# A change to a kernel

A Trainium2 kernel in raw Bass. Each change is traced through the code before it is run; then its result is given, and at the end why.

## The inputs

From the reference program:

~~~python
kernel_name = 'mk_sandwich_d2_jaxref_r8_a190e8'
~~~

The reference program's inputs, by name, type and shape:

~~~text
L0_attn_x: float32 [4, 1024, 128]
L0_attn_norm_w: float32 [128]
L0_attn_norm_b: float32 [128]
L0_attn_qkv_w: float32 [384, 128]
L0_attn_qkv_b: float32 [384]
L0_attn_proj_w: float32 [128, 128]
L0_attn_proj_b: float32 [128]
L0_ffn_w_up: float32 [512, 128]
L0_ffn_w_down: float32 [128, 512]
L1_attn_Wq: float32 [128, 128]
L1_attn_bq: float32 [128]
L1_attn_Wk: float32 [128, 128]
L1_attn_bk: float32 [128]
L1_attn_Wv: float32 [128, 128]
L1_attn_bv: float32 [128]
L1_attn_Wo: float32 [128, 128]
L1_attn_bo: float32 [128]
L1_ffn_Wg: float32 [128, 24]
L1_ffn_W1: float32 [24, 128, 512]
L1_ffn_b1: float32 [24, 512]
L1_ffn_W2: float32 [24, 512, 128]
L1_ffn_b2: float32 [24, 128]
L1_ffn_ln_hid_w: float32 [4, 512]
L1_ffn_ln_hid_b: float32 [4, 512]
L1_ffn_ln_out_w: float32 [128]
L1_ffn_ln_out_b: float32 [128]
~~~

## The kernel

This version passes the check below. Parts that the changes do not touch are left out, as marked.

~~~python
from contextlib import ExitStack
import numpy as np
import concourse.bass as bass
from concourse import mybir
F32 = mybir.dt.float32
BF16 = mybir.dt.bfloat16
I32 = mybir.dt.int32
ALU = mybir.AluOpType
ACT = mybir.ActivationFunctionType
AX = mybir.AxisListType
P = 128
B, L, D = 4, 1024, 128
T = B * L // P
TB = L // P
FF = 512
FC = FF // P
# ... lines 17 to 74 left out
def first_layers(nc, R, A, S):
    with ExitStack() as ctx:
# ... lines 77 to 101 left out
        up, dn, pk = sb("a_up", [P, FF]), sb("a_dn", [P, FF]), sb("a_pk", [P, FF])
# ... lines 103 to 122 left out
        H = sb("f_h", [P, 2, FC, CH])
        SQ = sb("f_sq", [P, 3, FC, CH])
# ... lines 125 to 128 left out
        n_var, n_std, n_scale, n_z, n_z_pool, n_mm1 = (sem("n_" + n) for n in ("var", "std", "scale", "z", "z_pool", "mm1"))
# ... lines 130 to 148 left out
        def _(act):
# ... lines 150 to 153 left out
            act.dma_start(up[:], A["w_up"]).then_inc(w_in, 16)
# ... lines 155 to 168 left out
            def std(b):
                tb = slice(b * TB, (b + 1) * TB)
                act.wait_ge(var_done, B + b + 1)
                nc.scalar.activation(r1[:, tb], v128[:, tb], ACT.Sqrt, bias=R["c_eps"],
                                     scale=1.0 / D).then_inc(std_done, 1)
            def normed(b):
                act.wait_ge(nmr_done, b + 1)
                for t in range(b * TB, (b + 1) * TB):
                    y = nc.scalar.activation(Y[:, t, :], Y[:, t, :], ACT.Identity, bias=nmr[:, t:t + 1],
                                             scale=r1[:, t:t + 1])
                y.then_inc(y_done, 1)
# ... lines 180 to 223 left out
            std(0)
            normed(0)
            std(1)
            normed(1)
            std(2)
            f_std(0)
            normed(2)
            f_zt(0)
            f_std(1)
            for k in range(NCH):
                if k + 1 < NCH and k != 1:
                    f_zt(k + 1)
                if k >= 2:
                    act.wait_ge(down_mm, k - 1)
                    act.wait_ge(sq_done, FC * (k - 1))
                for f in range(FC):
                    act.wait_ge(up_mm, FC * k + f + 1)
                    nc.scalar.activation(H[:, k % 2, f, :], pF[f % 2][:], ACT.Gelu).then_inc(h_done, 1)
                if k == 1:
                    std(3)
# ... lines 244 to 266 left out
        def _(pool):
# ... lines 268 to 289 left out
            for k in range(NCH - 1):
                pool.wait_ge(sq_done, FC * (k + 1))
# ... lines 292 to 312 left out
        def _(v):
            c = Chain(v, vs)
            def fold_weights():
# ... lines 316 to 318 left out
                c.mark(nc.vector.tensor_reduce(ab[:, 0:1], up[:], AX.X, ALU.add, apply_absolute_value=True))
# ... lines 320 to 345 left out
            def normed(b):
                tb = slice(b * TB, (b + 1) * TB)
                v.wait_ge(std_done, b + 1)
                c.mark(nc.vector.reciprocal(r2[:, tb], r2[:, tb]))
                nc.vector.reciprocal(r1[:, tb], r1[:, tb]).then_inc(r_ready, 1)
                c.wait()
                for t in range(b * TB, (b + 1) * TB):
                    z = nc.vector.tensor_scalar(Z[:, t, 0:D], X[:, t, :], mean[:, t:t + 1], r2[:, t:t + 1],
                                                ALU.subtract, ALU.mult)
                    if t % TB == TB - 1:
                        z.then_inc(z_done, 1)
# ... lines 357 to 404 left out
            def squares(k):
                for f in range(FC):
                    v.wait_ge(h_done, FC * k + f + 1)
# ... lines 408 to 449 left out
            def added(b, count=TB):
                tb = slice(b * TB, b * TB + count)
                v.wait_ge(u_done, b + 1)
                c.run(nc.vector.tensor_tensor(X[:, tb, :], X[:, tb, :], f_Z[:, tb, :], ALU.add))
            def square_sums(k):
                v.wait_ge(sq_done, FC * (k + 1))
# ... lines 456 to 468 left out
            for b in range(B):
# ... lines 470 to 472 left out
                normed(b)
# ... lines 474 to 477 left out
            for b in range(B):
                v.wait_ge(g_mm, b + 1)
                nc.vector.tensor_copy(Gs[:, b, :], pW[b][:, 0:D + 1]).then_inc(g_done, 1)
                if b == 1:
                    ternary(up, R["up_t"], 0)
# ... lines 483 to 518 left out
            for k in range(NCH):
# ... lines 520 to 545 left out
                if k == 5:
                    added(0)
# ... lines 548 to 551 left out
            added(1)
# ... lines 553 to 558 left out
            added(2, 4)
            f_scales(3)
            last_normed()
            added(3)
        @block.tensor
        def _(pe):
# ... lines 565 to 615 left out
            def output(b, k):
                if b >= 1:
                    pe.wait_ge(o_read, 2 * b + k - 1)
                for j in range(4):
                    t = b * TB + 4 * k + j
                    last = mm(pO[k][:, j * P:(j + 1) * P], ZT[:, t * P:(t + 1) * P], N1[:, b, :], start=True, stop=True)
                last.then_inc(o_mm, 1)
# ... lines 623 to 630 left out
            for b in range(B):
                pe.wait_ge(n_done, b + 1)
                output(b, 0)
                if b + 1 < B:
                    m(b + 1)
                output(b, 1)
# ... lines 637 to 648 left out
            def up(k):
                pe.wait_ge(f_zt_done, k + 1)
                if k == 0:
                    pe.wait_ge(signs_done, 1)
                for f in range(FC):
                    n = FC * k + f
                    if n >= 2:
                        pe.wait_ge(h_done, n - 1)
                    mm(pF[f % 2][:], R["up_t"][:, f * P:(f + 1) * P], f_ZT[:, k * CH:(k + 1) * CH],
                       start=True, stop=True).then_inc(up_mm, 1)
            def down(k):
                pe.wait_ge(h_done, FC * (k + 1))
# ... lines 661 to 666 left out
                for j in range(4):
                    for f in range(FC):
                        last = mm(pD[k % 2][:, j * P:(j + 1) * P], H[:, k % 2, f, j * P:(j + 1) * P],
                                  R["down_t"][:, f * P:(f + 1) * P], start=f == 0, stop=f == FC - 1)
# ... lines 671 to 685 left out
            for k in range(NCH):
# ... lines 687 to 690 left out
                up(k)
# ... lines 692 to 730 left out
def second_projections(nc, R, A, S):
    with ExitStack() as ctx:
# ... lines 733 to 803 left out
        def _(act):
            def std(b):
                tb = slice(b * TB, (b + 1) * TB)
                act.wait_ge(var_done, b)
                nc.scalar.activation(r1[:, tb], v128[:, tb], ACT.Sqrt, bias=R["c_eps"],
                                     scale=1.0 / D).then_inc(std_done, 1)
# ... lines 810 to 812 left out
            def normed(k):
                act.wait_ge(scaled, k // 2)
                for t in range(4 * k, 4 * k + 4):
                    z = nc.scalar.activation(Z[:, t - TB, :], X[:, t, :], ACT.Identity, bias=nmr[:, t:t + 1],
                                             scale=r1[:, t:t + 1])
                z.then_inc(z_done, 1)
# ... lines 819 to 827 left out
            std(1)
            for k in range(NCH):
                for w in range(2):
# ... lines 831 to 846 left out
                    if w == 0 and k + 2 < NCH:
                        normed(k + 2)
                    if i % 4 == 1 and i // 4 + 2 < B:
                        std(i // 4 + 2)
# ... lines 851 to 1002 left out
        self.nc, self.R, self.S, self.again = nc, R, S, again
# ... lines 1004 to 1012 left out
        nc, R, S = self.nc, self.R, self.S
# ... lines 1014 to 1032 left out
        nc, R, NS = self.nc, self.R, self.NS
# ... lines 1034 to 1055 left out
        nc, R, NS = self.nc, self.R, self.NS
# ... lines 1057 to 1078 left out
HB = 2 * B
HU = NQ
G = HU * TB
NX = 4
# ... lines 1083 to 1085 left out
def ring_slots():
    slots = []
    for g in range(G):
        slots += [("score", 2 * g), ("score", 2 * g + 1)]
        if g % TB == 4:
            slots.append(("output", (g // TB - 1) % HU))
        slots += [("late", i) for step, i, _ in LATE if step == g]
    return slots
SLOTS = ring_slots()
BUFFER = {slot: n % RING for n, slot in enumerate(SLOTS)}
GR = 4
GT = T // GR
NE = 24
CAP = -(-2 * GT * P // NE)
ROWS = 96
EB = 4
NB = NE // EB
TPB = 3
NT = NB * TPB
NXS = 4
FLIGHT = 4
# ... lines 1107 to 1121 stand in the diff
FIRST = {s: sum(LENGTH[q[0]] for q in STAGES[:i]) for i, s in enumerate(STAGES)}
def place(stage, h, j):
    n = h * NT + j if stage in "xh" else h * 2 * GT + j
    return FIRST[f"{stage}{n // LENGTH[stage]}"] + n % LENGTH[stage]
def landed(engine, R, k):
    engine.wait_ge(R["landed"][k % FLIGHT], 16 * (k // FLIGHT + 1))
def gather(nc, R, k, dst, rows, idx, op=ALU.bypass):
    if k >= FLIGHT:
        landed(nc.gpsimd, R, k - FLIGHT)
    nc.gpsimd.indirect_dma_start(dst, None, rows, bass.IndirectOffsetOnAxis(ap=idx, axis=0),
                                 compute_op=op).then_inc(R["landed"][k % FLIGHT], 16)
def gather_x(nc, R, n):
    h, eb = n // NB, n % NB
    for j in range(TPB):
        gather(nc, R, place("x", h, TPB * eb + j), R["XS"][n % NXS][:, j, :],
               R["x_tokens"][h // 2].rearrange("t p d -> (t p) d"), R["IDX"][:, h, 0, TPB * eb + j:TPB * eb + j + 1])
def up_products(nc, R, bank, XT, n, j):
    experts = range(n % NB * EB, (n % NB + 1) * EB)
    for q, e in enumerate(experts):
        nc.tensor.matmul(bank[32 * q:32 * q + 32, :], XT[:, j * P + 32 * q:j * P + 32 * q + 32], R["W1"][:, e, :],
                         start=True, stop=False)
    for q, e in enumerate(experts):
# ... lines 1144 to 1146 left out
class Room:
    def __init__(self, *parts):
        self.parts, self.used = parts, [0] * len(parts)
    def take(self, *shape, dtype=F32):
        n = int(np.prod(shape))
        words = n if dtype in (F32, I32) else n // 2
        k = next(i for i, ap in enumerate(self.parts) if self.used[i] + words <= ap.shape[-1])
# ... lines 1154 to 1159 left out
class Routes:
    def __init__(self, room, buffers):
# ... lines 1162 to 1171 left out
        self.MAP = room.take(3, NB, EB)[0:ROWS]
# ... lines 1173 to 1185 left out
class Choice:
    def __init__(self, nc, v, c, R, W, pair):
        self.nc, self.v, self.c, self.R, self.W, self.pair = nc, v, c, R, W, pair
# ... lines 1189 to 1254 left out
        nc, R, MAP = self.nc, self.R, self.W.MAP
# ... lines 1256 to 1261 left out
    def last_rows(self, h, bank):
        nc, R = self.nc, self.R
        slots = bank[:, 0:TPB * 3 * NB].rearrange("p (j q e) -> p q e j", j=TPB, q=3)
# ... lines 1265 to 1283 left out
def last_products(nc, pe, R, W, bank, h):
    pe.wait_ge(R["map_read"], h + 1)
    for j in range(TPB):
        for g in range(EB):
            last = nc.tensor.matmul(bank[32 * g:32 * g + 32, j * 3 * NB:(j + 1) * 3 * NB],
                                    R["ident"][0:ROWS, 32 * j:32 * j + 32], W.MAP[:, :, :, g], start=True, stop=True)
    last.then_inc(R["last_mm"], 1)
def late_products(nc, pe, R, OT, k, i, bank):
    if i % 2:
        pe.wait_ge(R["late_read"], k * NX + (i - NX))
# ... lines 1294 to 1302 left out
    last.then_inc(R["late_mm"], 1)
class LateChain:
    def __init__(self, nc, v, c, R, OT, banks):
        self.nc, self.v, self.c, self.R, self.OT, self.banks = nc, v, c, R, OT, banks
        self.st, self.top, self.ix, self.low, self.LG = (R[n] for n in ("l_st", "l_top", "l_ix", "l_low", "l_lg"))
        self.mean, self.v128, self.r1, self.t1, self.t2 = R["l_small"]
    def read(self, p, i):
        nc, R = self.nc, self.R
        self.v.wait_ge(R["late_mm"], p * NX + (i + 1))
# ... lines 1312 to 1314 left out
        if i == 1:
            if p:
                self.v.wait_ge(R["x_out"], 16 * p)
# ... lines 1318 to 1328 left out
    def output_statistics(self, p):
        self.v.wait_ge(self.R["late_read"], p * NX + 2)
# ... lines 1331 to 1343 left out
    def normed(self, p):
        for t in range(TH):
            y = self.nc.vector.tensor_scalar(self.R["SO"][:, t, :], self.R["X"][:, self.tiles(p).start + t, :],
                                             self.mean[:, t:t + 1], self.r1[:, t:t + 1], ALU.subtract, ALU.mult)
        y.then_inc(self.R["yb_done"], 1)
    def choices(self, p):
        nc, c, R = self.nc, self.c, self.R
        self.v.wait_ge(R["late_read"], (p + 1) * NX)
# ... lines 1352 to 1371 left out
def second_scores(nc, R, A, S, DR):
    with ExitStack() as ctx:
# ... lines 1374 to 1390 left out
        output_bank = lambda hu: pS[BUFFER["output", hu]][:, 0:CH]
# ... lines 1392 to 1406 left out
        def over_halves(engine, half):
# ... lines 1408 to 1410 left out
            for k in range(UNROLLED, HB):
                half(k, False)
        @block.sync
        def _(sp):
# ... lines 1415 to 1440 left out
            for n in range(2, HB * NQ):
# ... lines 1442 to 1455 left out
        def _(act):
            def half(k, first):
                for g in range(G):
                    for pair in range(2):
                        act.wait_ge(scores, k * (2 * G) + (2 * g + pair + 1))
                        if pair == 0 and (g >= 4 or not first):
                            act.wait_ge(av_done, k * G + (g - 3))
# ... lines 1463 to 1469 left out
            with act.Fori(B + 1, HB) as k:
                half(k, False)
        @block.gpsimd
        def _(pool):
# ... lines 1474 to 1507 left out
            pool.wait_ge(R["x_out"], 16 * B)
# ... lines 1509 to 1511 left out
            for n in range(UB):
# ... lines 1513 to 1515 left out
                if n + NXS < 2 * NB:
                    if n + NXS == NB:
# ... lines 1518 to 1521 left out
        def _(v):
            c = Chain(v, vs)
            chain = LateChain(nc, v, c, R, OT[:], [late_bank(i) for i in range(NX)])
# ... lines 1525 to 1537 left out
            def unit_read(k, hu):
                v.wait_ge(av_done, k * G + TB * (hu + 1))
                nc.vector.tensor_copy(AS[hu % 2][:], acc_of(k, hu)[:]).then_inc(acc_read, 1)
                if k * NQ + hu + 2 < HB * NQ:
# ... lines 1542 to 1551 left out
            def up_read(step):
                if step not in UP_STEPS:
                    return
                i = UP_STEPS.index(step)
# ... lines 1556 to 1561 left out
                if t == 0:
                    v.wait_ge(R["x_saved"], 16 * B)
# ... lines 1564 to 1569 left out
            def looped_half(k):
# ... lines 1571 to 1574 left out
                for hu in range(HU):
# ... lines 1576 to 1582 left out
                    if k and hu == 0:
# ... lines 1584 to 1586 left out
                        chain.normed(p)
# ... lines 1588 to 1595 left out
            def first_unit(k, at):
# ... lines 1597 to 1611 left out
                chain.normed(k - 1)
# ... lines 1613 to 1640 left out
            def fourth_unit(k, at):
# ... lines 1642 to 1651 left out
                if k < HB - 1:
# ... lines 1653 to 1656 left out
                if k < HB - 1:
# ... lines 1658 to 1668 left out
            for k in range(UNROLLED, HB):
                first_unit(k, k * G)
                second_unit(k, k * G + TB)
                third_unit(k, k * G + 2 * TB)
                fourth_unit(k, k * G + 3 * TB)
        @block.tensor
        def _(pe):
            def buffer_free(k, first, slot):
                n = SLOTS.index(slot) - RING
                if first and n >= 0 and SLOTS[n] in (("output", HU - 1), ("late", 0), ("late", 1), ("late", 2), ("late", 3)):
# ... lines 1679 to 1682 left out
                if what == "score":
                    pe.wait_ge(exp_done, k * (2 * G) + (i + 1 - (2 * G if n < 0 else 0)))
                if what == "output":
                    pe.wait_ge(o_done, k * HU + (i + 1 - (HU if i == HU - 1 else 0)))
                if what == "late":
                    pe.wait_ge(R["late_read"], k * NX + (i + 1 - NX))
# ... lines 1689 to 1701 left out
            def av(k, first, g):
# ... lines 1703 to 1707 left out
                pe.wait_ge(exp_done, k * (2 * G) + (2 * g + 2))
# ... lines 1709 to 1740 left out
            def early_up(step):
                if step not in UP_STEPS:
                    return
                i = UP_STEPS.index(step)
# ... lines 1745 to 1752 left out
                if j < 0:
                    for t in range(TPB):
                        landed(pe, R, place("x", n // NB, n % NB * TPB + t))
# ... lines 1756 to 1760 left out
            def half(k, first):
                unrolled = isinstance(k, int) and k >= UNROLLED
                for g in range(G):
# ... lines 1764 to 1769 left out
                    if g % TB == 4 and (g > TB or not first):
                        hu = (g // TB - 1) % HU
                        buffer_free(k, first, ("output", hu))
# ... lines 1773 to 1778 left out
                    if first and g == G - 1:
                        pe.wait_ge(w_in, 48)
                    if unrolled:
                        route(k * G + g)
                        early_up(k * G + g)
            exact.tensor(pe)
            over_halves(pe, half)
            av(HB - 1, False, G - 2)
            av(HB - 1, False, G - 1)
            transposes(HB - 1, False, HU - 1)
def token_rows(sp, R, p):
    t = p % B * TH
    sp.wait_ge(R["yb_done"], p + 1)
    sp.dma_start(R["x_tokens"][p // B][t:t + TH].rearrange("t p d -> p t d"), R["SO"][:]).then_inc(R["x_out"], 16)
    t = p % B * TB + p // B * TH
    sp.dma_start(R["x_rows"][t:t + TH].rearrange("t p d -> p t d"), R["X"][:, t:t + TH, :]).then_inc(R["x_saved"], 16)
def expert_layers(nc, R, A, DR):
    with ExitStack() as ctx:
# ... lines 1797 to 1804 left out
        HT = [kept.take(TPB * P) for c in range(FC)]
# ... lines 1806 to 1812 left out
        base = lambda h, half, i: places[(0 if h == GR - 1 else NGA) + 2 * i + half]
        YN, XO = (lambda h, half: base(h, half, 0)), (lambda h, half: base(h, half, 1))
        spare = X[:].rearrange("p t d -> p (t d)")
        ring = [HS[:, t, :] for t in range(NT)] + [spare[:, t * FF:(t + 1) * FF] for t in range(NR * TPB - NT - 1)]
        ring.append(R["SO"][:].rearrange("p t d -> p (t d)"))
        row = lambda t: ring[t % (NR * TPB)]
# ... lines 1819 to 1823 left out
        lno = free[:, 0:2 * D].rearrange("p (k d) -> p k d", k=2)
        ssq, r1 = (free[:, 2 * D + NT * i:2 * D + NT * (i + 1)] for i in range(2))
        sto = free[:, 292:292 + 6 * GT].rearrange("p (t s) -> p t s", s=6)
        omean, ov, or1, ot1, ot2 = (free[:, 340 + GT * i:340 + GT * (i + 1)] for i in range(5))
        pX, pH, pN = pb("e_px"), [pb("e_ph0"), pb("e_ph1")], [pb("e_pn0"), pb("e_pn1")]
        pY = [pb("e_py0"), pb("e_py1")]
        pM = pb("e_pm")
        w_in, yn_in = sem("e_w_in"), [sem(f"e_yn_in{i}") for i in range(2)]
        out_done = [sem(f"e_out_done{i}") for i in range(2)]
        (xt_mm, xt_done, h_mm, hs_done, n_done, hn_mm, ht_done, y_mm, ys_done, ya_read, o_done,
         sq_done, std_done, ov_done, od_done, add_done) = (sem("e_" + n) for n in (
             "xt_mm", "xt_done", "h_mm", "hs_done", "n_done", "hn_mm", "ht_done", "y_mm", "ys_done",
             "ya_read", "o_done", "sq_done", "std_done", "ov_done", "od_done", "add_done"))
        h_out = [sem(f"e_h_out{h}") for h in range(GR)]
        ys_out = [sem(f"e_ys_out{i}") for i in range(2)]
# ... lines 1839 to 1854 stand in the diff
                for j in range(TPB):
                    m = n * TPB + j
# ... lines 1857 to 1864 stand in the diff
                h, eb = m // NB, m % NB
                sp.wait_ge(ys_done, m + 1)
                sp.dma_start(DR["y"][h][eb * EB:(eb + 1) * EB, :, :].rearrange("e r d -> r e d"), YS[m % 2][:]
                             ).then_inc(ys_out[m % 2], 16)
            def x_store(h, half):
                sp.wait_ge(o_done, 2 * h + half + 1)
                for b in range(2):
                    t = (2 * half + b) * TB + 2 * h
                    sp.dma_start(DR["out"][t * P:(t + 2) * P, :].rearrange("(t p) d -> p t d", p=P),
                                 XO(h, half)[:, 2 * b:2 * b + 2, :]).then_inc(out_done[half], 16)
            def x_load(h, half):
                if h == GR - 1:
                    sp.wait_ge(add_done, kept_adds(GR * NT))
                elif h:
                    sp.wait_ge(out_done[half], 32 * h)
                for b in range(2):
                    t, tok = (2 * half + b) * TB + 2 * h, (2 * half + b) * TH + h % 2 * 2
                    sp.dma_start(YN(h, half)[:, 2 * b:2 * b + 2, :], R["x_tokens"][h // 2][tok:tok + 2].rearrange("t p d -> p t d")
                                 ).then_inc(yn_in[half], 16)
                    sp.dma_start(XO(h, half)[:, 2 * b:2 * b + 2, :], R["x_rows"][t:t + 2].rearrange("t p d -> p t d")
                                 ).then_inc(yn_in[half], 16)
            sp.dma_start(lno, A["ln_out"].partition_broadcast(P)).then_inc(w_in, 16)
            for i in range(NST):
                sp.wait_ge(R["st_out"][i], staged_count(i, UB * TPB))
            for n in range(NB):
                own_load(n)
# ... lines 1891 to 1904 stand in the diff
                    sp.wait_ge(R["rows_done"], GR)
                    x_load(0, 0)
                    x_load(0, 1)
                if (h, j) in ((2, 0), (2, 1), (3, 0), (3, 3)):
                    x_store(h - 2, int(j > 0))
            x_load(3, 0)
            x_load(3, 1)
            for h in (2, 3):
                x_store(h, 0)
                x_store(h, 1)
            for half in range(2):
                sp.wait_ge(out_done[half], 32 * GR)
        @block.gpsimd
        def _(pool):
            token_numbers(nc, pool, R, W, 1)
            def inputs(first, end):
                for n in range(first, end):
                    if n % NB == 0 or n == first:
                        pool.wait_ge(R["rows_done"], n // NB + 1)
                    if n == 2 * NB:
                        pool.wait_ge(R["x_out"], 16 * HB)
                    if n - NXS >= UB:
                        pool.wait_ge(xt_mm, n - NXS - UB + 1)
                    gather_x(nc, R, n)
            def partners(first, end):
                h = first // NB
                for i in range(NST):
                    if h < 2:
                        pool.wait_ge(R["st_out"][i], staged_count(i, min(UB, (h + 1) * NB) * TPB))
                if (h + 1) * NB > UB:
                    pool.wait_ge(h_out[h], 16 * TPB * ((h + 1) * NB - max(UB, h * NB)))
                for t in range(first * TPB, end * TPB):
                    n = kept_adds(t)
                    if t // TPB in ACCUMULATED:
                        dst, op = row(t), ALU.add
                        if t // TPB < UB:
                            pool.wait_ge(own_in[t // TPB], 16 * TPB)
                    else:
                        dst, op = GA[n % NGA], ALU.bypass
                        if n == 0:
                            pool.wait_ge(R["rows_done"], GR)
                        if n >= NGA:
                            pool.wait_ge(add_done, n - NGA + 1)
                    gather(nc, R, place("h", h, t - h * NT), dst, DR["h"][h].rearrange("t p f -> (t p) f"),
                           IDX[:, h, 1, t - h * NT:t - h * NT + 1], op)
            def results(first, end):
                h = first // GT
                for i in range(2):
                    pool.wait_ge(ys_out[i], (h + 1) * NB // 2 * 16)
                if h >= 1:
                    pool.wait_ge(ya_read, 2 * h + (end - h * GT - 1) // (GT // 2) - 1)
                else:
                    pool.wait_ge(R["rows_done"], GR)
                for i in range(first - h * GT, end - h * GT):
# ... lines 1959 to 1973 stand in the diff
            inputs(18, 19)
            partners(11, 12)
            inputs(19, 20)
            results(4, 6)
            inputs(20, 21)
            results(6, 8)
            inputs(21, 22)
            partners(12, 14)
            inputs(22, 23)
            partners(14, 15)
            inputs(23, 24)
            partners(15, 16)
            results(8, 10)
            partners(16, 17)
            results(10, 12)
            partners(17, 18)
            results(12, 16)
            partners(18, 24)
            results(16, 20)
            results(20, 24)
            results(24, 28)
            results(28, 32)
        @block.tensor
        def _(pe):
            mm = nc.tensor.matmul
            def x_transposes(n):
                for j in range(TPB):
                    landed(pe, R, place("x", n // NB, n % NB * TPB + j))
                if n > UB:
                    pe.wait_ge(xt_done, n - UB)
                for j in range(TPB):
# ... lines 2005 to 2010 stand in the diff
                    if m >= 2:
                        pe.wait_ge(hs_done, m - 1)
                    up_products(nc, R, pH[m % 2], XT[n % 2], n, j).then_inc(h_mm, 1)
            def h_transposes(m, c):
                k = FC * m + c
                if c == 0:
                    pe.wait_ge(n_done, m + 1)
                if k >= 2:
                    pe.wait_ge(ht_done, k - 1)
                for j in range(TPB):
                    tr = nc.tensor.transpose(pN[k % 2][:, j * P:(j + 1) * P],
                                             row(m * TPB + j)[:, c * P:(c + 1) * P], ident[:])
                tr.then_inc(hn_mm, 1)
            def down(m, c):
                eb, out = m % NB, pY[m % 2]
# ... lines 2026 to 2031 left out
                pe.wait_ge(ht_done, FC * m + c + 1)
                for e in range(EB):
                    last = mm(out[0:ROWS, e * D:(e + 1) * D], HT[c][:, e * ROWS:(e + 1) * ROWS], W2[:, eb * EB + e, c, :],
                              start=False, stop=c == FC - 1, skip_group_check=True)
# ... lines 2036 to 2041 left out
                    for i in range(GT):
                        position_products(nc, R, W, pM, h, i)
            def routes(h):
                pe.wait_ge(R["hot_done"], 2 * (h + 1))
                if h == 2:
                    pe.wait_ge(R["pos_read"], GR)
                else:
                    pe.wait_ge(R["rows_done"], h)
                map_products(nc, R, W, pM, h, range(2 * GT))
                last_products(nc, pe, R, W, pM, h)
            late = lambda i: late_products(nc, pe, R, OT, HB, i, pN[i % 2])
            for i in range(NX):
                late(i)
            pe.wait_ge(R["late_read"], HB * NX)
            for c in range(FC):
# ... lines 2057 to 2080 stand in the diff
                act.wait_ge(xt_mm, n + 1 - UB)
                if n >= UB + 2:
# ... lines 2083 to 2093 stand in the diff
                if t // TPB in ACCUMULATED:
                    landed(act, R, place("h", t // NT, t % NT))
                else:
                    act.wait_ge(add_done, kept_adds(t + 1))
                if t >= 1:
                    act.wait_ge(sq_done, t)
                nc.scalar.activation(squares, row(t), ACT.Square,
                                     accum_out=ssq[:, t % NT:t % NT + 1]).then_inc(sq_done, 1)
            def root(m):
                act.wait_ge(sq_done, TPB * (m + 1))
                ts = slice(m % NB * TPB, (m % NB + 1) * TPB)
                nc.scalar.activation(r1[:, ts], ssq[:, ts], ACT.Sqrt, bias=R["c_ln_eps"],
                                     scale=1.0 / FF).then_inc(std_done, 1)
            def std(m):
                for t in range(m * TPB, (m + 1) * TPB):
                    square(t)
                root(m)
            def relu(m, ahead):
                h = m // NB
                for c in range(FC):
                    k = FC * m + c
                    act.wait_ge(hn_mm, k + 1)
                    if m >= 1:
                        act.wait_ge(y_mm, FC * (m - 1) + c + 1)
                    src = pN[k % 2][:, 0:TPB * P].rearrange("p (j g s) -> p j g s", j=TPB, g=EB)
# ... lines 2119 to 2125 stand in the diff
            act.wait_ge(R["late_mm"], HB * NX - 3)
            std(0)
            std(1)
# ... lines 2129 to 2153 stand in the diff
                nc.scalar.activation(or1[:, ts], ov[:, ts], ACT.Sqrt, bias=R["c_ln_eps" if eps == LN_EPS else "c_eps"],
                                     scale=1.0 / D).then_inc(od_done, 1)
        @block.vector
        def _(v):
            c = Chain(v, vs)
            chain = LateChain(nc, v, c, R, OT, [pN[i % 2] for i in range(NX)])
            choice = Choice(nc, v, c, R, W, 1)
            def added(m):
                if m in ACCUMULATED:
                    return
                if m < UB:
                    v.wait_ge(own_in[m], 16 * TPB)
                for t in range(m * TPB, (m + 1) * TPB):
                    landed(v, R, place("h", t // NT, t % NT))
                    nc.vector.tensor_tensor(row(t), row(t), GA[kept_adds(t) % NGA], ALU.add).then_inc(add_done, 1)
            def normed(m):
                ts = slice(m % NB * TPB, (m % NB + 1) * TPB)
                v.wait_ge(std_done, m + 1)
                c.run(nc.vector.reciprocal(r1[:, ts], r1[:, ts]))
                for t in range(m * TPB, (m + 1) * TPB):
                    y = nc.vector.tensor_scalar(row(t), row(t), r1[:, t % NT:t % NT + 1], None, ALU.mult)
                y.then_inc(n_done, 1)
            def result(m):
                h, eb = m // NB, m % NB
                v.wait_ge(y_mm, FC * (m + 1))
                if m >= 2:
                    v.wait_ge(ys_out[m % 2], 16 * (m // 2))
                nc.vector.tensor_tensor(YS[m % 2][:], pY[m % 2][0:ROWS, :].rearrange("p (e d) -> p e d", e=EB),
                                        G96[0:ROWS, h, eb * EB:(eb + 1) * EB].unsqueeze(2).broadcast_to([ROWS, EB, D]),
                                        ALU.mult).then_inc(ys_done, 1)
# ... lines 2184 to 2199 left out
                    c.mark(nc.vector.tensor_scalar(y, y, omean[:, t:t + 1], or1[:, t:t + 1], ALU.subtract, ALU.mult))
                c.wait()
            def collected(h, half):
                y, ya = YN(h, half), YA[:, half * GT // 2:(half + 1) * GT // 2, :, :]
                v.wait_ge(yn_in[half], 64 * (h + 1))
                for j in range(GT * half, GT * half + GT):
                    landed(v, R, place("y", h, j))
                c.run(nc.vector.tensor_tensor(y, y, ya[:, :, 0, :], ALU.add))
                nc.vector.tensor_tensor(y, y, ya[:, :, 1, :], ALU.add).then_inc(ya_read, 1)
            def summed(h, half):
                v.wait_ge(ya_read, 2 * h + half + 1)
                normalise(h, half, LN_EPS)
            def output(h, half):
                y, x = YN(h, half), XO(h, half)
                for k, op in ((0, ALU.mult), (1, ALU.add)):
# ... lines 2215 to 2228 stand in the diff
            chain.output_statistics(p)
            chain.inverse_deviation()
            chain.output_normed()
            chain.residual(p)
            chain.inverse_deviation()
            chain.normed(p)
            chain.read(p, 2)
            normed(0)
            chain.read(p, 3)
            normed(1)
            chain.choices(p)
            choice.prefixes()
            choice.positions(2, pM)
            choice.positions(3, pM)
            choice.gates()
            normed(2)
            result(0)
            choice.values()
            choice.spread(2)
            normed(3)
            result(1)
            choice.map_rows(2, pM)
            choice.last_rows(2, pM)
            choice.spread(3)
            normed(4)
            result(2)
            choice.map_rows(3, pM)
# ... lines 2256 to 2299 stand in the diff
            for half in range(2):
                collected(3, half)
                summed(3, half)
                output(3, half)
SIGNALS = ("x_saved", "late_mm", "late_read", "yb_done", "x_out", "ex_ready", "ex_done", "pf_done", "pos_mm", "pos_read", "iota_done",
           "tok_done", "hot_done", "map_mm", "map_read", "last_mm", "rows_done", "ln_in", "w2_in")
def build(nc, A, out):
    with ExitStack() as ctx:
        sb = lambda n, s, d=F32: ctx.enter_context(nc.sbuf_tensor(n, s, d))
        consts = sb("consts", [P, 8])
        R = {
            "X": sb("x_res", [P, T, D]), "ident": sb("ident", [P, P]), "ones": sb("ones", [P, P]),
            "c_eps": consts[:, 0:1], "c_eps2": consts[:, 1:2], "c_ln_eps": consts[:, 2:3],
        }
        flag = sb("flag", [1, 8], I32)
# ... lines 2315 to 2338 left out
        R["W1"], R["W2"] = sb("w_1", [P, NE, FF]), sb("w_2", [P, NE, FC, D])
        R["x_tokens"] = [nc.dram_tensor(f"x_tokens{i}", (T // 2, P, D), F32, kind="Internal").ap() for i in range(2)]
        R["x_rows"] = nc.dram_tensor("x_rows", (T, P, D), F32, kind="Internal").ap()
        R["EX"] = sb("gate_exponents", [P, GR, B, 2, NE + 1])[:]
        R["eidx"], R["quarter"] = (sb(n, [P, GR, B, 2, 2])[:] for n in ("experts_chosen", "quarter"))
        R["iota"] = sb("iota", [P, NE])[:]
        R["onesb"], R["before"] = (R["ones"][:, i * P // 2:(i + 1) * P // 2].bitcast(BF16) for i in range(2))
        R["IDX"], R["G128"], R["G96"] = sb("rows_of", [P, GR, 2, NT], I32), sb("gate_of", [P, GR, NT]), sb("gate_96", [P, GR, NE])
        R["take"], R["lnh"] = sb("take", [P, T, 2], I32), sb("ln_hid", [P, 2, GR, FC])
# ... lines 2348 to 2355 left out
        DR = {"out": out,
              "h": [nc.dram_tensor(f"h_rows{h}", (NT, P, FF), F32, kind="Internal").ap() for h in range(GR)],
              "y": [nc.dram_tensor(f"y_rows{h}", (NE, ROWS, D), F32, kind="Internal").ap() for h in range(GR)]}
        second_scores(nc, R, A, S, DR)
        expert_layers(nc, R, A, DR)
def layout(inputs):
    a = {k: np.asarray(v) for k, v in inputs.items()}
    f = lambda z: np.ascontiguousarray(z, dtype=np.float32)
    w, bq = a["L0_attn_qkv_w"], a["L0_attn_qkv_b"]
    got = {
# ... lines 2366 to 2372 left out
        "w_down": f(a["L0_ffn_w_down"].T.reshape(FC, P, D).transpose(1, 0, 2).reshape(P, FF)),
# ... lines 2374 to 2399 left out
    got["ln_hid"] = f(ln.reshape(2, GR, FC, P).transpose(3, 0, 1, 2))
    got["ln_out"] = f(np.stack([a["L1_ffn_ln_out_w"], a["L1_ffn_ln_out_b"]]))
    return got
def kernel(**inputs):
# ... lines 2404 to 2406 left out
    arrays = layout(inputs)
# ... lines 2408 to 2413 left out
~~~

## The check

Each version is built for the chip and then run in the instruction-level simulator with its race detector on. The run must end, and the outputs must be finite and agree with the reference within bounds. A version can fail by a data race, a semaphore race, a deadlock, NaN or inf, wrong values, a read of memory that it has not written, or a refusal by the build. The simulator fills memory that was never written with NaN and refuses most reads of bytes that still belong to an earlier tile.

## Change 1, to the kernel above

~~~diff
--- before.py
+++ after.py
@@ -1107,15 +1107,15 @@
 EARLY = 6
 NR = 9
 NGA = 4
-UB = 10
+UB = 6
 UNROLLED = 4
 SINGLE = UNROLLED * HU + 2
 ROUTE_STEPS = {"places": (160, 162), "rows": ((170, 172), (181, 183)), "tiles": (173, 184)}
-UP_STEPS = [s for s in range(186, G * HB) if s % TB in (0, 2, 4, 5, 7)][:UB * (TPB + 1)]
+UP_STEPS = [s for s in range(186, G * HB) if s % TB in (2, 5, 7)][:UB * (TPB + 1)]
 NST = 4
-STAGES = ("x0 x1 x2 x3 x4 x5 x6 x7 x8 x9 x10 x11 "
-          "h0 h1 h2 h3 h4 h5 h6 x12 x13 h7 x14 x15 "
-          "h8 x16 h9 x17 y0 y1 h10 y2 y3 x18 h11 x19 y4 y5 x20 y6 y7 x21 "
+STAGES = ("x0 x1 x2 x3 x4 x5 x6 x7 x8 x9 "
+          "h0 h1 h2 h3 x10 h4 x11 h5 x12 x13 x14 x15 "
+          "h6 h7 x16 h8 x17 h9 y0 y1 h10 y2 y3 x18 h11 x19 y4 y5 x20 y6 y7 x21 "
           "h12 h13 x22 h14 x23 h15 y8 y9 h16 y10 y11 h17 y12 y13 y14 y15 "
           "h18 h19 h20 h21 h22 h23 y16 y17 y18 y19 y20 y21 y22 y23 y24 y25 y26 y27 y28 y29 y30 y31").split()
 LENGTH = {"x": TPB, "h": TPB, "y": 2}
@@ -1839,16 +1839,18 @@
         vs = sem("e_vec")
         block = ctx.enter_context(nc.Block())
         NU = GR * NB
-        ACCUMULATED = (0, 1, 2, 3, 4, 5, 6, 7, 11, 17, 21, 22, 23)
+        ACCUMULATED = (0, 1, 2, 3, 4, 5, 11, 17, 21, 22, 23)
         kept_adds = lambda t: sum(u // TPB not in ACCUMULATED for u in range(t))
         ROOTS = ((2, 0, EPS), (2, 1, LN_EPS), (2, 1, EPS), (3, 0, LN_EPS), (3, 0, EPS), (3, 1, LN_EPS), (3, 1, EPS))
         own_in = [sem(f"e_own_in{n}") for n in range(UB)]
         def staged_count(i, tiles):
             return 16 * len(range(i, tiles, NST))
-        def ups(m):
-            return {1: (10,), 2: (11,), 5: (12,), 6: (13, 14), 7: (15, 16), 8: (17,)}.get(m, (m + 9,) if 9 <= m <= 14 else ())
-        def inputs_behind(m):
-            return {0: (10,), 1: (11,), 4: (12,), 5: (13,), 6: (14, 15), 7: (16, 17), 8: (18,)}.get(m, (m + 10,) if 9 <= m <= 13 else ())
+        def ahead_of(m):
+            return range(m + NB, m + NR) if m in (NB, 2 * NB) else ()
+        def beside(m):
+            if m < NB:
+                return {0: (6, 7), 1: (8, 9), 2: (10,), 3: (11,)}.get(m, ())
+            return (m + NR,) if m % NB < 2 * NB - NR and m // NB + 1 < GR else ()
         @block.sync
         def _(sp):
             def h_store(n):
@@ -1857,8 +1859,6 @@
                     sp.wait_ge(hs_done, m + 1 - UB * TPB)
                     sp.dma_start(DR["h"][n // NB][m % NT, :, :], row(m)).then_inc(h_out[n // NB], 16)
             def own_load(n):
-                if n >= NR:
-                    sp.wait_ge(hn_mm, FC * (n - NR + 1))
                 for m in range(n * TPB, (n + 1) * TPB):
                     sp.dma_start(row(m), DR["h"][n // NB][m % NT, :, :]).then_inc(own_in[n], 16)
             def y_store(m):
@@ -1891,14 +1891,13 @@
             token_rows(sp, R, HB - 1)
             sp.wait_ge(R["x_out"], 16 * HB)
             sp.wait_ge(R["x_saved"], 16 * HB)
-            sp.wait_ge(R["late_mm"], HB * NX - 1)
-            for n in range(NB, UB):
-                own_load(n)
             for m in range(NU):
                 h, j = m // NB, m % NB
                 if (h, j) in ((2, 1), (2, 2), (3, 1), (3, 4)):
                     x_load(h - 1, int(j > 1))
-                for n in ups(m):
+                for n in ahead_of(m):
+                    h_store(n)
+                for n in beside(m):
                     h_store(n)
                 y_store(m)
                 if m == NB - 1:
@@ -1959,15 +1958,17 @@
                     for k in range(2):
                         gather(nc, R, place("y", h, 2 * i + k), YA[:, i, k, :], DR["y"][h].rearrange("e r d -> (e r) d"),
                                take[:, h * GT + i, k:k + 1])
-            partners(0, 6)
-            partners(6, 7)
-            inputs(12, 14)
-            partners(7, 8)
-            inputs(14, 16)
+            partners(0, 4)
+            inputs(10, 11)
+            partners(4, 5)
+            inputs(11, 12)
+            partners(5, 6)
+            inputs(12, 16)
+            partners(6, 8)
+            inputs(16, 17)
             partners(8, 9)
-            inputs(16, 17)
+            inputs(17, 18)
             partners(9, 10)
-            inputs(17, 18)
             results(0, 2)
             partners(10, 11)
             results(2, 4)
@@ -2005,6 +2006,8 @@
                     tr = nc.tensor.transpose(pX[:, j * P:(j + 1) * P], XS[n % NXS][:, j, :], ident[:])
                 tr.then_inc(xt_mm, 1)
             def up(n):
+                if n + 1 < NU:
+                    x_transposes(n + 1)
                 pe.wait_ge(xt_done, n + 1 - UB)
                 for j in range(TPB):
                     m = (n - UB) * TPB + j
@@ -2057,24 +2060,24 @@
                 h_transposes(0, c)
             pe.wait_ge(R["w2_in"], 48)
             for m in range(NU):
+                for n in ahead_of(m):
+                    up(n)
+                if m and m % NB == 0:
+                    for c in range(FC):
+                        h_transposes(m, c)
                 for c in range(FC):
                     down(m, c)
                     if m == 0 and c == FC - 1:
                         positions()
                         h_transposes(1, FC - 2)
-                    if m < NU - 1 and (m or c != FC - 2):
+                    if m % NB < NB - 1 and (m or c != FC - 2):
                         h_transposes(m + 1, c)
-                behind = inputs_behind(m)
                 if m == 0:
-                    x_transposes(10)
-                for i, n in enumerate(ups(m)):
+                    x_transposes(NB)
+                for i, n in enumerate(beside(m)):
                     up(n)
-                    for k in behind[i:i + 1]:
-                        x_transposes(k)
-                if m in (2, 3):
-                    routes(m)
-                if m == 4:
-                    x_transposes(12)
+                    if m < 2 and i == 0:
+                        routes(m + 2)
         @block.scalar
         def _(act):
             def xt(n):
@@ -2083,11 +2086,16 @@
                     act.wait_ge(h_mm, TPB * (n - UB - 1))
                 nc.scalar.copy(XT[n % 2][:], pX[:, 0:TPB * P]).then_inc(xt_done, 1)
             def hidden(n):
+                if n + 1 < NU:
+                    xt(n + 1)
                 for j in range(TPB):
                     m = n * TPB + j
                     act.wait_ge(h_mm, m + 1 - UB * TPB)
-                    if j == 0:
+                    if n >= NR and j == 0:
                         act.wait_ge(hn_mm, FC * (n - NR + 1))
+                    if n == NB and j == 0:
+                        act.wait_ge(R["x_saved"], 16 * HB)
+                        act.wait_ge(R["x_out"], 16 * HB)
                     nc.scalar.activation(row(m), pH[m % 2][:], ACT.Copy,
                                          scale=G128[:, n // NB, m % NT:m % NT + 1]).then_inc(hs_done, 1)
             def square(t):
@@ -2119,7 +2127,7 @@
                     nc.scalar.activation(HT[c][:].rearrange("p (g j s) -> p j g s", g=EB, j=TPB), src,
                                          ACT.Relu, bias=lnh[:, 1, h, c:c + 1], scale=lnh[:, 0, h, c:c + 1]
                                          ).then_inc(ht_done, 1)
-                    if ahead < NU and c < TPB:
+                    if ahead // NB == h and c < TPB:
                         square(ahead * TPB + c)
                         if c == TPB - 1:
                             root(ahead)
@@ -2129,25 +2137,28 @@
             relu(0, NU)
             exponents(nc, act, R, 1)
             std(2)
-            for m in range(NU):
-                x = m + 1
-                if x < NU:
-                    if x + 2 in (2 * NB, 3 * NB):
-                        relu(x, NU)
-                    elif x + 1 in (2 * NB, 3 * NB):
-                        relu(x, x + 1)
-                        std(x + 2)
-                    else:
-                        relu(x, x + 2)
-                behind = inputs_behind(m)
-                if m == 0:
-                    xt(10)
-                for i, n in enumerate(ups(m)):
+            for j in range(NB):
+                if j < NB - 1:
+                    relu(j + 1, j + 3)
+                if j == 0:
+                    xt(NB)
+                for n in beside(j):
                     hidden(n)
-                    for k in behind[i:i + 1]:
-                        xt(k)
-                if m == 4:
-                    xt(12)
+            for h in range(1, GR):
+                m = h * NB
+                for n in ahead_of(m)[0:1]:
+                    hidden(n)
+                std(m)
+                for n in ahead_of(m)[1:]:
+                    hidden(n)
+                std(m + 1)
+                relu(m, NU)
+                std(m + 2)
+                for j in range(NB):
+                    if j < NB - 1:
+                        relu(m + j + 1, m + j + 3)
+                    for n in beside(m + j):
+                        hidden(n)
             for i, (h, half, eps) in enumerate(ROOTS):
                 ts = slice(half * GT // 2, (half + 1) * GT // 2)
                 act.wait_ge(ov_done, i + 1)
@@ -2215,14 +2226,6 @@
                     c.run(nc.vector.tensor_tensor(y, y, lno[:, k:k + 1, :].broadcast_to([P, GT // 2, D]), op))
                 normalise(h, half, EPS)
                 nc.vector.tensor_tensor(x, x, y, ALU.add).then_inc(o_done, 1)
-            def added_behind(m):
-                for b in (2 * NB, 3 * NB):
-                    if m + 4 == b:
-                        return
-                    if m + 3 == b:
-                        added(b)
-                if m + 4 < NU:
-                    added(m + 4)
             p = HB - 1
             chain.read(p, 0)
             chain.read(p, 1)
@@ -2256,44 +2259,70 @@
             choice.last_rows(3, pM)
             normed(5)
             result(3)
-            normed(6)
             result(4)
-            added_behind(4)
-            normed(7)
-            result(5)
-            added_behind(5)
+            added(NB)
+            result(NB - 1)
             v.wait_ge(w_in, 16)
-            for m in range(NB, NU):
-                if m + 2 < NU:
-                    normed(m + 2)
-                if m == 9:
+            for h in range(1, GR - 1):
+                m = h * NB
+                added(m + 1)
+                normed(m)
+                added(m + 2)
+                normed(m + 1)
+                if h == 2:
+                    collected(0, 1)
+                    summed(0, 1)
+                added(m + 3)
+                normed(m + 2)
+                result(m)
+                if h == 2:
+                    output(0, 1)
+                added(m + 4)
+                normed(m + 3)
+                result(m + 1)
+                added(m + 5)
+                normed(m + 4)
+                if h == 2:
+                    collected(1, 0)
+                    summed(1, 0)
+                result(m + 2)
+                normed(m + 5)
+                if h == 1:
                     collected(0, 0)
                     summed(0, 0)
-                if m == 11:
-                    collected(0, 1)
-                    summed(0, 1)
-                if m == 14:
-                    collected(1, 0)
-                    summed(1, 0)
-                result(m)
-                added_behind(m)
-                if m == 9:
+                if h == 2:
+                    output(1, 0)
+                result(m + 3)
+                if h == 1:
                     output(0, 0)
-                if m == 12:
-                    output(0, 1)
-                if m == 15:
-                    output(1, 0)
-                if m == 16:
+                if h == 2:
                     collected(1, 1)
-                if m == 18:
-                    summed(1, 1)
-                if m == 19:
-                    output(1, 1)
-                if m == 21:
-                    collected(2, 0)
-                    summed(2, 0)
-                if m == 22:
-                    collected(2, 1)
+                result(m + 4)
+                added(m + 6)
+                result(m + 5)
+            m = (GR - 1) * NB
+            added(m + 1)
+            normed(m)
+            added(m + 2)
+            normed(m + 1)
+            added(m + 3)
+            normed(m + 2)
+            result(m)
+            summed(1, 1)
+            added(m + 4)
+            normed(m + 3)
+            result(m + 1)
+            output(1, 1)
+            added(m + 5)
+            normed(m + 4)
+            result(m + 2)
+            normed(m + 5)
+            result(m + 3)
+            collected(2, 0)
+            summed(2, 0)
+            result(m + 4)
+            collected(2, 1)
+            result(m + 5)
             output(2, 0)
             summed(2, 1)
             output(2, 1)
~~~

### Trace

1. The diff, in order.
- Constants: `UB` goes from 10 to 6, `UP_STEPS` is thinned to residues (2, 5, 7), and `STAGES` (the `landed` numbering) is reordered.
- `ACCUMULATED` loses units 6 and 7. `ups` and `inputs_behind` give way to `ahead_of` and `beside`.
- Sync: `own_load` loses its `hn_mm` wait. The `own_load(6..9)` loop and its `late_mm` wait go. `h_store` follows the new helpers.
- Pool: the first calls of `partners` and `inputs` are reordered.
- PE: `up(n)` now starts with `x_transposes(n+1)`. `ahead_of` work precedes the transposes at m=6 and 12. `routes(2)` and `routes(3)` (bank `pM`) move from m=2 and 3 to m=0 and 1.
- ACT: `hidden(n)` starts with `xt(n+1)`, waits on `hn_mm` only for n>=NR, and gains `x_saved` and `x_out` waits. The square guard and the loop change.
- Vector: `added_behind` goes, and the tail after `last_rows(3)` and `normed(5)` is rewritten.

2. Constants. G = 32 and HB = 8, so `UP_STEPS` draws from 186..255. It takes 3 steps from 186..191 and 3 from each later eight. It needs 6*4 = 24, reached at step 247, so no early unit is cut off.

3. Do the gathers still match `STAGES`? The Scores block issues x0..x9 (`n + NXS` for n<6). Pool then issues h0..h3, x10, h4, x11, h5, x12..x15, h6, h7, x16, h8, x17, h9, y0, y1, h10. `STAGES` lists the same order, and the tail from y2 is unchanged. `place` is consistent.

4. Input buffers. `inputs(10,11)` waits `xt_mm` >= 10-4-6+1 = 1, which is `x_transposes(6)`, the last reader of XS[2]. For n=15 the wait is 6, from `x_transposes(11)` inside `up(10)`. `xt(n)` writes XT[n%2] after `h_mm` >= 3*(n-7), so unit n-2 has been consumed. These agree.

5. Ring of 27 tiles. `hidden(9)` waits `hn_mm` >= 4, unit 0 transposed. `hidden(15)` waits 28; PE runs `h_transposes(6, c)` before `up(15)`. `hidden(23)` waits 60, unit 14 transposed, and at m=13 PE has done that. Units 6 to 8 have n<NR and occupy X and SO. Does dropping the `late_mm` wait expose SO? `hidden(6)` waits both stores at 16*HB. It also waits on `h_mm`, set by matmuls behind all `late(i)` on PE; the Trainium skill's TensorE page says matmuls complete in program order. That closes it.

6. Vector adds. Kept units are 6..10, 12..16 and 18..20, 39 tiles. The new tail calls `added` in the order 6,7,8,9,10,12,...,16,18,19,20, matching `kept_adds`. `GA` reuse waits `add_done` >= n-3. Squares run in tile order: std(0..2), then units 3, 4, 5 through `relu`, then std(6), std(7), std(8), and so on. That order fits the `sq_done` chain.

7. `routes` in its new place. PE for m=0:
- `down(0, c)` for c=0..3 with `positions()` and the transposes of unit 1, then `x_transposes(6)`.
- `for i, n in enumerate(beside(m)): up(n)` with `beside(0) = (6, 7)`: `up(6)`.
- `if m < 2 and i == 0: routes(m + 2)`: `routes(2)`.
- Only afterwards `up(7)`, then m=1 and `down(1, c)`.

Can `up(6)` finish? ACT does `relu(1,3)`, `xt(6)`, `hidden(6)`. Unit 3 lands from `partners(0,4)`, and the store waits come from Sync. It can.

8. Can the first wait of `routes(2)` be met? It asks `hot_done` >= 6 and `pos_read` >= 4. Vector runs `positions(2)`, `positions(3)`, `gates`, `normed(2)`, `result(0)`, `values`, `spread(2)`. `result(0)` needs `y_mm` >= 4, met by `down(0)`. `normed(2)` needs `std_done` >= 3, from `std(2)`. By their names and order these supply the counts, although the incrementing lines are left out.

9. Next, `routes(2)` issues `map_products` and then `last_products(..., 2)`, which begins `pe.wait_ge(R["map_read"], h + 1)`, here 3. It then multiplies by `W.MAP[:, :, :, g]`. Who raises `map_read` to 3? The body that does it is left out. Its printed counterpart is `choice.map_rows(2, pM)` on Vector, whose method holds `MAP = self.W.MAP`. The product reads MAP for h=2, so the wait must follow that call; `map_rows` for 0 and 1 accounts for counts 1 and 2.

10. When does Vector reach `map_rows(2, pM)`? The unchanged printed sequence is `choice.spread(2)`, `normed(3)`, `result(1)`, `choice.map_rows(2, pM)`. `normed(3)` is met: `relu(1,3)` squares unit 3. `result(1)` begins `v.wait_ge(y_mm, FC * (m + 1))`, that is `y_mm` >= 8.

11. Where can `y_mm` come from? `relu` waits `y_mm` >= FC*(m-1)+c+1 and `result` waits FC*(m+1), so the count is one per `down(m, c)`. After m=0 it stands at 4. Counts 5..8 come from `down(1, 0..3)`, which PE issues in the next trip of its loop, behind `routes(2)`. Could another engine raise it? `y_mm` reports products into `pY`, and only PE makes them.

12. The cycle is then complete. PE in `last_products(2)` waits for `map_read` = 3. Vector must pass `result(1)` first, and that waits for `y_mm` = 8. PE cannot issue `down(1)` until its wait passes. PE's queue can pull weight loads ahead, but the skill keeps matmuls in program order, so `down(1)` cannot overtake.

13. Check against the old placement. `routes(2)` ran at m=2, after `down(2)`, with `y_mm` at 12, so `result(1)` passed. `routes(3)` ran at m=3 with `y_mm` at 16, and `result(2)` (12) before `map_rows(3)` passed. In the new code `routes(3)` at m=1 would close the same kind of cycle: `map_rows(3)` lies behind `result(2)`, which needs 12 with only 8 available. The Vector part was not reordered with the PE part.

14. Other effects of the stall. Pool's `inputs(12,16)` waits `rows_done` >= 3, which `last_rows(2)` cannot give, so Pool stops too. ACT can pass through `hidden(6)`, then stops for work PE has not issued.

15. Weighing. Gather numbering, ring reuse, squares and adds all trace consistently. The cycle in steps 9 to 12 holds on every schedule and rests on printed waits, with only the incrementing bodies hidden. No earlier fault was found. The forecast is a hang early in the expert block, at the first `last_products` there.

Verdict before the run: it deadlocks (chance of passing: 4 in 100).

### Result

The version deadlocked.

~~~text
DeadlockException: Deadlock detected!
simulate(): machine quiescent with 51 timeline(s) still parked — deadlock:
  core 0 I-10319: parked on SemWait { wait: SyncWait { sync_type: semaphore, id: 221, ant_name: Some("x_map_read"), wait_mode: sem_ge_imm, wait_value: Some(3), wait_reg: None }, receive_overhead_ns: 29 }
  core 0 I-11979: parked on SemWait { wait: SyncWait { sync_type: semaphore, id: 171, ant_name: Some("e_xt_mm"), wait_mode: sem_ge_imm, wait_value: Some(3), wait_reg: None }, receive_overhead_ns: 4 }
  core 0 I-12848: parked on SemWait { wait: SyncWait { sync_type: semaphore, id: 164, ant_name: Some("e_y_mm"), wait_mode: sem_ge_imm, wait_value: Some(8), wait_reg: None }, receive_overhead_ns: 7 }
[cut]
~~~

## Trying a fix

Steps 9 to 13 found it: `x_map_read` 3 is `last_products` for h=2, and `e_y_mm` 8 is Vector's `result(1)`. Vector must map before `result(1)`; likewise before `result(2)` for `routes(3)`. Moving these results keeps the early routes. The message is cut.

~~~diff
--- before.py
+++ after.py
@@ -2250,12 +2250,12 @@
             choice.spread(2)
             normed(3)
-            result(1)
             choice.map_rows(2, pM)
             choice.last_rows(2, pM)
+            result(1)
             choice.spread(3)
             normed(4)
-            result(2)
             choice.map_rows(3, pM)
             choice.last_rows(3, pM)
+            result(2)
             normed(5)
             result(3)
~~~

Mapping group 2 now needs only `normed(3)`, fed by `relu(1, 3)` before the stall. `result(1)` then gets `y_mm` 8 from `down(1)`, and mapping group 3 needs only `normed(4)`, fed by `relu(2, 4)`. The results stay in order, so `YS` and `ys_done` keep their counts. Left-out bodies of `map_rows` and `last_rows` may hide a buffer constraint, and the rewritten later units have never run; the second risk weighs more. Chance of passing: 77 in 100.

The patched version passed the check.

The run confirms that the patched version completes and that the two moves together suffice; it was not run on a chip. Neither move was tested alone. The patch cures the fault and gives up the earlier places of `result(1)` and `result(2)`. Moving `routes` back to m = 2 and 3 is another place, untested.

"needs only `normed(3)`" is false: `result(0)`, needing `y_mm` 4, precedes that mapping too. "needs only `normed(4)`" omits `result(1)`. That `map_rows` raises `map_read` rests on a left-out body.

## Why change 1 failed

The deciding rule is that an engine's stream cannot go past its own unmet wait, so two streams stop when each holds the work the other awaits. It follows from in-order issue and is borne out by the parked waits. Before the change the tensor stream issued `down(2)` before `routes(2)` and `down(3)` before `routes(3)`, so `result(1)` and `result(2)` had their products. A chip would hang too (not run): the Trainium skill's page on debugging hangs names an unsatisfiable set of semaphore waits as a cause.

The trace in hindsight. The verdict was right, and by the real cause. Steps 9 to 12 decided it, and the message shows both waits they computed. Step 9 inferred the increment of `map_read` from a left-out body; the parked waits and the pass of the patched version support it. Step 14's claim that ScalarE passes `hidden(6)` fits the `e_xt_mm` wait for 3, likely that of `xt(8)` inside `hidden(7)`. Its claim about Pool starts from a printed `rows_done` wait, but the lines that raise `rows_done` are left out, and the cut message does not show it. Step 13's second cycle, `routes(3)` against `result(2)`, was never reached; the patched version does not have it, since `result(2)` now follows `choice.last_rows(3, pM)`.

To carry over. When work containing a cross-engine wait is moved earlier in one engine's stream, list every wait that precedes the awaited increment in the other engine's stream, and check that each can be met, directly or through a third engine, by what the first engine has already issued at the new place.
